# A change to a kernel

A Trainium2 kernel in raw Bass. Each change is traced through the code before it is run; then its result is given, and at the end why.

## The inputs

The reference program's inputs, by name, type and shape:

~~~text
r_dense_x: float32 [512, 128]
ids: int32 [512, 26]
tbl_0: float32 [1250, 128]
tbl_1: float32 [1250, 128]
tbl_2: float32 [1250, 128]
tbl_3: float32 [12500, 128]
tbl_4: float32 [125000, 128]
tbl_5: float32 [1000, 128]
tbl_6: float32 [1000, 128]
tbl_7: float32 [1000, 128]
tbl_8: float32 [1250, 128]
tbl_9: float32 [12500, 128]
tbl_10: float32 [1250, 128]
tbl_11: float32 [1250, 128]
tbl_12: float32 [1000, 128]
tbl_13: float32 [1250, 128]
tbl_14: float32 [1000, 128]
tbl_15: float32 [1250, 128]
tbl_16: float32 [1000, 128]
tbl_17: float32 [1250, 128]
tbl_18: float32 [1250, 128]
tbl_19: float32 [12500, 128]
tbl_20: float32 [1250, 128]
tbl_21: float32 [1000, 128]
tbl_22: float32 [1250, 128]
tbl_23: float32 [1250, 128]
tbl_24: float32 [1250, 128]
tbl_25: float32 [1250, 128]
W_top1: float32 [479, 512]
b_top1: float32 [512]
W_top2: float32 [512, 256]
b_top2: float32 [256]
W_top3: float32 [256, 1]
~~~

## The kernel

This version passes the check below.

~~~python
import numpy as np
from contextlib import ExitStack
import concourse.bass as bass
from concourse import mybir
F32 = mybir.dt.float32
BF16 = mybir.dt.bfloat16
I32 = mybir.dt.int32
I16 = mybir.dt.int16
ALU = mybir.AluOpType
ACT = mybir.ActivationFunctionType
P = 128
B = 512
D = 128
FEATURES = 26
ROWS = [1250, 1250, 1250, 12500, 125000, 1000, 1000, 1000, 1250, 12500, 1250, 1250, 1000,
        1250, 1000, 1250, 1000, 1250, 1250, 12500, 1250, 1000, 1250, 1250, 1250, 1250]
ONEHOT = [5, 6, 7, 12, 14]
GATHERED = [f for f in range(FEATURES) if f not in ONEHOT]
NG, NH = len(GATHERED), len(ONEHOT)
SLOTS = NG + NH + 1
SLOT_FEATURE = GATHERED + ONEHOT + [FEATURES]
PAD = 32
VH = 1000
HC = 8
HP = VH // HC
PARTS = 3
SG = P // NG
NGATHER = -(-B // SG)
STEP_SAMPLES = 2 * SG
STEPS = -(-B // STEP_SAMPLES)
GROUP = 4
PAIR = 2
UNITS = -(-STEPS // 2)
CQ = 7
XROWS = PAD - SLOTS
H1, H2 = 512, 256
C1, C2 = H1 // P, H2 // P
BN = 128
BLOCKS = B // BN
G_RING = 12
G_SEMS = 8
T_RING = 2
Z_RING = 3
WARM = 12
H_RING = 2
def gather_samples(g):
    return min(SG, B - g * SG)
def step_samples(k):
    return min(STEP_SAMPLES, B - k * STEP_SAMPLES)
def step_gathers(k):
    return [g for g in (2 * k, 2 * k + 1) if g < NGATHER]
def block_units(n):
    return -(-(n + 1) * BN // (2 * STEP_SAMPLES))
def columns(j):
    return min(CQ, SLOTS - j * CQ)
def tower(nc, table, gather_ids, gather_rows, hot_tables, hot_ids, x_t, x_rows, w1, b1, w2, b2, w3, out):
    with ExitStack() as ctx:
        def sb(name, shape, dt):
            return ctx.enter_context(nc.sbuf_tensor(name, shape, dt))
        def pb(name, shape, dt):
            return ctx.enter_context(nc.psum_tensor(name, shape, dt))
        def sem(name):
            return ctx.enter_context(nc.semaphore(name))
        ids_raw = sb("ids_raw", [SG * NG, NGATHER], I32)
        ids_rows = sb("ids_rows", [SG * NG, 2], F32)
        ids_clamped = sb("ids_clamped", [SG * NG, NGATHER], I32)
        row_ids = sb("row_ids", [SG * NG, NGATHER], I32)
        gathered = sb("gathered", [SG * NG, G_RING * 2, D], F32)
        identity = sb("identity", [P, P], F32)
        blank = sb("blank", [P, 512], BF16)
        hot_raw = sb("hot_raw", [HP, NH, B], I32)
        hot_clamped = sb("hot_clamped", [HP, NH, B], I16)
        chunk_row_i = sb("chunk_row_i", [HP, HC], I32)
        chunk_row = sb("chunk_row", [HP, HC], F32)
        tab = sb("tab", [HP, NH, HC * D], F32)
        part = sb("part", [HP, NH, PARTS, HC * D], BF16)
        mask = sb("mask", [HP, H_RING, HC, B], BF16)
        x_sb = sb("x_sb", [D, B], F32)
        emb = sb("emb", [D, B, PAD], F32)
        z = sb("z", [P, CQ, B], F32)
        w1_sb = sb("w1_sb", [P, CQ, H1], F32)
        w2_sb = sb("w2_sb", [P, C1, H2], F32)
        w3_sb = sb("w3_sb", [P, C2], F32)
        b1_sb = sb("b1_sb", [P, C1], F32)
        b2_sb = sb("b2_sb", [P, C2], F32)
        h1 = sb("h1", [P, C1, BN], F32)
        h2 = sb("h2", [P, C2, BN], F32)
        y = sb("y", [1, B], F32)
        p_t = pb("p_t", [P, T_RING, 512], F32)
        p_z = pb("p_z", [P, Z_RING, 512], F32)
        p_1 = pb("p_1", [P, 2, 512], F32)
        p_2 = pb("p_2", [P, 512], F32)
        ids_in = sem("ids_in")
        hot_ids_in = [sem(f"hot_ids_in{e}") for e in range(NH)]
        tab_in = [sem(f"tab_in{e}") for e in range(NH)]
        tab_half_in = sem("tab_half_in")
        x_in = sem("x_in")
        dense_in = sem("dense_in")
        blank_ready = sem("blank_ready")
        iota_done = sem("iota_done")
        zeroed = sem("zeroed")
        identity_ready = sem("identity_ready")
        ids_step = sem("ids_step")
        ids_ready = sem("ids_ready")
        gather_in = [sem(f"gather_in{i}") for i in range(G_SEMS)]
        chunk_row_ready = sem("chunk_row_ready")
        hot_ids_ready = sem("hot_ids_ready")
        mask_ready = sem("mask_ready")
        high_ready = sem("high_ready")
        rest_ready = sem("rest_ready")
        mid_ready = sem("mid_ready")
        low_ready = sem("low_ready")
        hot_done = sem("hot_done")
        hot_copied = sem("hot_copied")
        pad_ready = sem("pad_ready")
        x_copied = sem("x_copied")
        t_done = sem("t_done")
        t_copied = sem("t_copied")
        inter_done = sem("inter_done")
        z_low_copied = sem("z_low_copied")
        z_high_copied = sem("z_high_copied")
        z_pad_ready = sem("z_pad_ready")
        l1_done = sem("l1_done")
        h1_ready = sem("h1_ready")
        l2_done = sem("l2_done")
        h2_ready = sem("h2_ready")
        l3_done = sem("l3_done")
        y_ready = sem("y_ready")
        out_done = sem("out_done")
        N_DENSE = 9
        def copy_interactions(copy, u, quadrants, signal):
            steps = [k for k in (2 * u, 2 * u + 1) if k < STEPS]
            count = sum(step_samples(k) for k in steps) // GROUP
            first = 2 * u * STEP_SAMPLES
            for s in quadrants:
                src = p_z[32 * s:32 * s + SLOTS, u % Z_RING, 0:count * PAIR * SLOTS].rearrange("p (g c) -> p g c", g=count)
                for j in range(4):
                    dst = z[32 * j:32 * j + SLOTS, 0:columns(j), first:first + count * GROUP]
                    dst = dst.rearrange("p t (g s) -> p g t s", s=GROUP)
                    c = (s % PAIR) * SLOTS + j * CQ
                    last = copy(dst[:, :, :, s], src[:, :, c:c + columns(j)])
            last.then_inc(signal, 1)
        def half(h):
            return slice(h * HC * D // 2, (h + 1) * HC * D // 2)
        block = ctx.enter_context(nc.Block())
        @block.sync
        def _(sp):
            sp.dma_start(ids_raw[:], gather_ids).then_inc(ids_in, 16)
            sp.dma_start(hot_raw[:, 0, :], hot_ids[:, 0, :]).then_inc(hot_ids_in[0], 16)
            sp.dma_start(tab[:, 0, half(1)], hot_tables[0][:, half(1)]).then_inc(tab_half_in, 16)
            for e in range(1, NH):
                sp.dma_start(hot_raw[:, e, :], hot_ids[:, e, :]).then_inc(hot_ids_in[e], 16)
                sp.dma_start(tab[:, e, :], hot_tables[e]).then_inc(tab_in[e], 16)
            sp.dma_start(x_sb[:], x_t).then_inc(x_in, 16)
            sp.wait_ge(t_done, 5)
            for j in range(4):
                n = columns(j)
                sp.dma_start(z[32 * j + SLOTS:32 * j + PAD, 0:n, :], x_rows[j, :, 0:n, :]).then_inc(dense_in, 16)
            sp.dma_start(w1_sb[:], w1).then_inc(dense_in, 16)
            sp.dma_start(w2_sb[:], w2).then_inc(dense_in, 16)
            sp.dma_start(w3_sb[:], w3).then_inc(dense_in, 16)
            sp.dma_start(b1_sb[:], b1).then_inc(dense_in, 16)
            sp.dma_start(b2_sb[:], b2).then_inc(dense_in, 16)
            sp.wait_ge(y_ready, BLOCKS)
            sp.dma_start(out, y[:]).then_inc(out_done, 16)
            sp.wait_ge(out_done, 16)
        @block.gpsimd
        def _(pool):
            nc.gpsimd.iota(chunk_row_i[:], [[1, HC]], base=0, channel_multiplier=HC).then_inc(iota_done, 1)
            nc.gpsimd.memset(identity[:], 0.0).then_inc(zeroed, 1)
            pool.wait_ge(zeroed, 1)
            nc.gpsimd.affine_select(out=identity[:], in_=identity[:], compare_op=ALU.not_equal, fill=1.0,
                                    base=0, pattern=[[-1, P]], channel_multiplier=1).then_inc(identity_ready, 1)
            pool.wait_ge(ids_ready, 1)
            for k in range(STEPS):
                if k >= G_SEMS:
                    pool.wait_ge(gather_in[k % G_SEMS], 32 * (k // G_SEMS))
                if k >= G_RING:
                    pool.wait_ge(t_done, k - G_RING + 1)
                for g in step_gathers(k):
                    rows = gather_samples(g) * NG
                    nc.gpsimd.indirect_dma_start(
                        gathered[0:rows, g % (2 * G_RING), :], None, table,
                        bass.IndirectOffsetOnAxis(row_ids[0:rows, g:g + 1], 0)).then_inc(gather_in[k % G_SEMS], 16)
        @block.vector
        def _(dve):
            nc.vector.memset(blank[:], 0.0).then_inc(blank_ready, 1)
            dve.wait_ge(ids_in, 32)
            nc.vector.tensor_scalar(ids_clamped[:], ids_raw[:], 0.0, ids_rows[:, 0:1], ALU.max, ALU.min).then_inc(ids_step, 1)
            dve.wait_ge(ids_step, 1)
            nc.vector.tensor_scalar(row_ids[:], ids_clamped[:], ids_rows[:, 1:2], None, ALU.add).then_inc(ids_ready, 1)
            dve.wait_ge(iota_done, 1)
            nc.vector.tensor_copy(chunk_row[:], chunk_row_i[:]).then_inc(chunk_row_ready, 1)
            dve.wait_ge(chunk_row_ready, 1)
            def make_mask(e):
                dve.wait_ge(hot_ids_in[e], 16)
                nc.vector.tensor_scalar(hot_clamped[:, e, :], hot_raw[:, e, :], 0, VH - 1, ALU.max, ALU.min).then_inc(hot_ids_ready, 1)
                dve.wait_ge(hot_ids_ready, e + 1)
                if e >= H_RING:
                    dve.wait_ge(hot_done, e - H_RING + 1)
                for c in range(HC):
                    nc.vector.tensor_scalar(mask[:, e % H_RING, c, :], hot_clamped[:, e, :], chunk_row[:, c:c + 1],
                                            None, ALU.is_equal).then_inc(mask_ready, 1)
            def make_rest(e):
                for h in range(2):
                    dve.wait_ge(high_ready, 2 * e + h + 1)
                    nc.vector.tensor_tensor(tab[:, e, half(h)], tab[:, e, half(h)], part[:, e, 0, half(h)],
                                            ALU.subtract).then_inc(rest_ready, 1)
            def make_low(e):
                for h in range(2):
                    dve.wait_ge(mid_ready, 2 * e + h + 1)
                    nc.vector.tensor_tensor(part[:, e, 2, half(h)], tab[:, e, half(h)], part[:, e, 1, half(h)],
                                            ALU.subtract).then_inc(low_ready, 1)
            make_mask(0)
            make_rest(0)
            make_low(0)
            make_mask(1)
            for e in range(1, NH):
                make_rest(e)
                if e + 1 < NH:
                    make_mask(e + 1)
                make_low(e)
            nc.vector.memset(z[96:128, CQ - 1, :], 0.0).then_inc(z_pad_ready, 1)
            nc.vector.memset(emb[:, :, SLOTS:PAD], 0.0).then_inc(pad_ready, 1)
            def layer1_out(n, bank):
                if n >= 1:
                    dve.wait_ge(l2_done, n)
                dve.wait_ge(l1_done, 2 * n + bank + 1)
                for c in (2 * bank, 2 * bank + 1):
                    at = c % 2 * BN
                    last = nc.vector.tensor_scalar(h1[0:64, c, 0:BN], p_1[0:64, c // 2, at:at + BN],
                                                   b1_sb[0:64, c:c + 1], 0.0, ALU.add, ALU.max)
                last.then_inc(h1_ready, 1)
            dve.wait_ge(dense_in, 16 * N_DENSE)
            for what, i in ORDER:
                if what == "interact" and (i % 2 == 1 or i == STEPS - 1):
                    dve.wait_ge(inter_done, i // 2 + 1)
                    copy_interactions(nc.vector.tensor_copy, i // 2, (0, 1), z_low_copied)
                if what == "layer1" and i % 2 == 1:
                    layer1_out(i // C1, i % C1 // 2)
        @block.scalar
        def _(act):
            act.dma_start(ids_rows[:], gather_rows).then_inc(ids_in, 16)
            act.dma_start(tab[:, 0, half(0)], hot_tables[0][:, half(0)]).then_inc(tab_in[0], 16)
            def cut_high(e):
                act.wait_ge(tab_in[e], 16)
                for h in range(2):
                    if e == 0 and h == 1:
                        act.wait_ge(tab_half_in, 16)
                    nc.scalar.copy(part[:, e, 0, half(h)], tab[:, e, half(h)]).then_inc(high_ready, 1)
            def cut_mid(e):
                for h in range(2):
                    act.wait_ge(rest_ready, 2 * e + h + 1)
                    nc.scalar.copy(part[:, e, 1, half(h)], tab[:, e, half(h)]).then_inc(mid_ready, 1)
            def copy_hot(e):
                act.wait_ge(hot_done, e + 1)
                nc.scalar.copy(emb[:, :, NG + e], p_1[:, e % 2, :]).then_inc(hot_copied, 1)
            def copy_t(k):
                act.wait_ge(t_done, k + 1)
                n = step_samples(k)
                first = k * STEP_SAMPLES
                nc.scalar.copy(emb[:, first:first + n, 0:NG],
                               p_t[:, k % T_RING, 0:n * NG].rearrange("p (n f) -> p n f", f=NG)).then_inc(t_copied, 1)
            def layer1_out(n, bank):
                if n >= 1:
                    act.wait_ge(l2_done, n)
                act.wait_ge(l1_done, 2 * n + bank + 1)
                for c in (2 * bank, 2 * bank + 1):
                    at = c % 2 * BN
                    last = nc.scalar.activation(h1[64:128, c, 0:BN], p_1[64:128, c // 2, at:at + BN],
                                                ACT.Relu, bias=b1_sb[64:128, c:c + 1])
                last.then_inc(h1_ready, 1)
            def layer2_out(n):
                act.wait_ge(l2_done, n + 1)
                if n >= 1:
                    act.wait_ge(l3_done, n)
                for c in range(C2):
                    last = nc.scalar.activation(h2[:, c, 0:BN], p_2[:, c * BN:(c + 1) * BN],
                                                ACT.Relu, bias=b2_sb[:, c:c + 1])
                last.then_inc(h2_ready, 1)
            def layer3_out(n):
                act.wait_ge(l3_done, n + 1)
                nc.scalar.copy(y[:, n * BN:(n + 1) * BN], p_2[0:1, 0:BN]).then_inc(y_ready, 1)
            cut_high(0)
            cut_mid(0)
            cut_high(1)
            act.wait_ge(x_in, 16)
            nc.scalar.copy(emb[:, :, SLOTS - 1], x_sb[:]).then_inc(x_copied, 1)
            for what, i in transposes_first(ORDER):
                if what == "hot":
                    if i + 2 < NH:
                        cut_high(i + 2)
                    if i + 1 < NH:
                        cut_mid(i + 1)
                    copy_hot(i)
                if what == "transpose":
                    copy_t(i)
                if what == "interact" and (i % 2 == 1 or i == STEPS - 1):
                    if i == 1:
                        act.wait_ge(dense_in, 16 * N_DENSE)
                    u = i // 2
                    act.wait_ge(inter_done, u + 1)
                    copy_interactions(nc.scalar.copy, u, (2, 3), z_high_copied)
                if what == "layer1" and i % 2 == 1:
                    layer1_out(i // C1, i % C1 // 2)
                if what == "layer2":
                    layer2_out(i)
                if what == "layer3":
                    layer3_out(i)
        @block.tensor
        def _(pe):
            def one_hot(e):
                if e >= 2:
                    pe.wait_ge(hot_copied, e - 1)
                for i, ready in enumerate((high_ready, mid_ready, low_ready)):
                    for c in range(HC):
                        if c % (HC // 2) == 0:
                            pe.wait_ge(ready, 2 * e + c // (HC // 2) + 1)
                        if i == 0:
                            pe.wait_ge(mask_ready, e * HC + c + 1)
                        last = nc.tensor.matmul(p_1[:, e % 2, :], part[:, e, i, c * D:(c + 1) * D], mask[:, e % H_RING, c, :],
                                                start=(i == 0 and c == 0), stop=(i == PARTS - 1 and c == HC - 1))
                last.then_inc(hot_done, 1)
            def transpose(k):
                if k == 0:
                    pe.wait_ge(identity_ready, 1)
                pe.wait_ge(gather_in[k % G_SEMS], 16 * len(step_gathers(k)) + 32 * (k // G_SEMS))
                if k >= T_RING:
                    pe.wait_ge(t_copied, k - T_RING + 1)
                at = 0
                for g in step_gathers(k):
                    rows = gather_samples(g) * NG
                    last = nc.tensor.transpose(p_t[:, k % T_RING, at:at + rows], gathered[0:rows, g % (2 * G_RING), :],
                                               identity[0:rows, 0:rows])
                    at += rows
                last.then_inc(t_done, 1)
            def interact(k):
                if k == 0:
                    pe.wait_ge(hot_copied, NH)
                    pe.wait_ge(pad_ready, 1)
                    pe.wait_ge(x_copied, 1)
                u = k // 2
                if k % 2 == 0 and u >= Z_RING:
                    pe.wait_ge(z_low_copied, u - Z_RING + 1)
                    pe.wait_ge(z_high_copied, u - Z_RING + 1)
                pe.wait_ge(t_copied, k + 1)
                w = PAIR * SLOTS
                for g in range(step_samples(k) // GROUP):
                    at = (k % 2 * (STEP_SAMPLES // GROUP) + g) * w
                    for half in range(2):
                        first = k * STEP_SAMPLES + g * GROUP + half * PAIR
                        last = nc.tensor.matmul(p_z[64 * half:64 * half + 64, u % Z_RING, at:at + w],
                                                emb[:, first:first + PAIR, :], emb[:, first:first + PAIR, 0:SLOTS],
                                                start=True, stop=True)
                if k % 2 == 1 or k == STEPS - 1:
                    last.then_inc(inter_done, 1)
            def layer1(n, c):
                if c == 0:
                    pe.wait_ge(z_low_copied, block_units(n))
                    pe.wait_ge(z_high_copied, block_units(n))
                if n == 0 and c == 0:
                    pe.wait_ge(dense_in, 16 * N_DENSE)
                    pe.wait_ge(z_pad_ready, 1)
                if n >= 1 and c % 2 == 0:
                    pe.wait_ge(h1_ready, 4 * n - 2 + c)
                at = c % 2 * BN
                for t in range(CQ):
                    last = nc.tensor.matmul(p_1[:, c // 2, at:at + BN], w1_sb[:, t, c * P:(c + 1) * P],
                                            z[:, t, n * BN:(n + 1) * BN], start=(t == 0), stop=(t == CQ - 1))
                if c % 2 == 1:
                    last.then_inc(l1_done, 1)
            def layer2(n):
                pe.wait_ge(h1_ready, 4 * (n + 1))
                if n >= 1:
                    pe.wait_ge(y_ready, n)
                for m in range(C2):
                    for c in range(C1):
                        last = nc.tensor.matmul(p_2[:, m * BN:(m + 1) * BN], w2_sb[:, c, m * P:(m + 1) * P],
                                                h1[:, c, 0:BN], start=(c == 0), stop=(c == C1 - 1))
                last.then_inc(l2_done, 1)
            def layer3(n):
                pe.wait_ge(h2_ready, n + 1)
                for c in range(C2):
                    last = nc.tensor.matmul(p_2[0:1, 0:BN], w3_sb[:, c:c + 1], h2[:, c, 0:BN],
                                            start=(c == 0), stop=(c == C2 - 1))
                last.then_inc(l3_done, 1)
            pe.wait_ge(blank_ready, 1)
            for i in range(WARM):
                nc.tensor.matmul(p_2[:], blank[:, 0:P], blank[:], start=True, stop=True)
            for what, i in ORDER:
                if what == "hot":
                    one_hot(i)
                if what == "transpose":
                    transpose(i)
                if what == "interact":
                    interact(i)
                if what == "layer1":
                    layer1(i // C1, i % C1)
                if what == "layer2":
                    layer2(i)
                if what == "layer3":
                    layer3(i)
def order():
    now = START
    done = {}
    todo = []
    next_of = dict.fromkeys(TIMES, 0)
    last = {"transpose": STEPS, "interact": STEPS, "hot": NH, "layer1": BLOCKS * C1, "layer2": BLOCKS, "layer3": BLOCKS}
    def at(what, i):
        never = float("inf")
        if what == "transpose":
            return GATHER_START + GATHER_STEP * (i + 1)
        if what == "hot":
            return START
        if what == "interact":
            return max(done.get(("transpose", min(i + 1, STEPS - 1)), never), done.get(("hot", NH - 1), never) + COPY,
                       done.get(("transpose", i), never) + COPY)
        if what == "layer1":
            return done.get(("interact", min(2 * block_units(i // C1), STEPS) - 1), never) + 2 * COPY
        if what == "layer2":
            return done.get(("layer1", C1 * i + C1 - 1), never) + 2 * COPY
        return done.get(("layer2", i), never) + 2 * COPY
    while any(next_of[w] < last[w] for w in last):
        open_work = [(w, next_of[w]) for w in TIMES if next_of[w] < last[w]]
        ready = [x for x in open_work if at(*x) <= now]
        if not ready:
            now = min(at(*x) for x in open_work)
            continue
        what, i = ready[0]
        now += TIMES[what]
        done[what, i] = now
        next_of[what] += 1
        todo.append((what, i))
    return todo
def transposes_first(todo):
    todo = list(todo)
    for n in range(len(todo) - 1):
        if todo[n][0] == "interact" and todo[n + 1][0] == "transpose" and todo[n + 1][1] < STEPS - 1:
            todo[n], todo[n + 1] = todo[n + 1], todo[n]
    return todo
START, GATHER_START, GATHER_STEP, COPY = 6.5, 6.4, 2.08, 0.6
TIMES = {"transpose": 0.22, "interact": 0.48, "layer3": 0.5, "layer2": 1.8, "layer1": 1.5, "hot": 5.2}
ORDER = order()
def kernel(**inputs):
    import concourse.bacc as bacc
    from concourse.bass_utils import run_bass_kernel_spmd as run
    a = {name: np.asarray(v) for name, v in inputs.items()}
    ids = a["ids"]
    table = np.concatenate([a[f"tbl_{f}"] for f in GATHERED])
    padded = np.zeros((NGATHER * SG, NG), ids.dtype)
    padded[:B] = ids[:, GATHERED]
    gather_ids = padded.reshape(NGATHER, SG * NG).T
    rows = [ROWS[f] for f in GATHERED]
    first = [sum(rows[:i]) for i in range(NG)]
    gather_rows = np.array([[r - 1, s] for r, s in zip(rows, first)] * SG, np.float32)
    hot_tables = np.stack([a[f"tbl_{f}"].reshape(HP, HC * D) for f in ONEHOT])
    hot_ids = ids[:, ONEHOT].T
    x = a["r_dense_x"]
    w1 = np.zeros((4, PAD, CQ, H1), np.float32)
    x_rows = np.zeros((4, XROWS, CQ, B), np.float32)
    pair = {}
    for i in range(FEATURES + 1):
        for j in range(i + 1, FEATURES + 1):
            pair[i, j] = len(pair)
    for q in range(1, SLOTS):
        for p in range(q):
            w1[q // CQ, p, q % CQ] = a["W_top1"][pair[tuple(sorted((SLOT_FEATURE[p], SLOT_FEATURE[q])))]]
    for d in range(D):
        c, r = divmod(d, XROWS)
        w1[c // CQ, SLOTS + r, c % CQ] = a["W_top1"][len(pair) + d]
        x_rows[c // CQ, r, c % CQ] = x[:, d]
    arrays = {
        "table": table,
        "gather_ids": gather_ids,
        "gather_rows": gather_rows,
        "hot_tables": hot_tables,
        "hot_ids": hot_ids.reshape(1, NH * B),
        "x_t": x.T,
        "x_rows": x_rows,
        "w1": w1.reshape(P, CQ, H1),
        "b1": a["b_top1"].reshape(C1, P).T,
        "w2": a["W_top2"].reshape(C1, P, H2).transpose(1, 0, 2),
        "b2": a["b_top2"].reshape(C2, P).T,
        "w3": a["W_top3"].reshape(C2, P).T,
    }
    arrays = {f"in_{name}": np.ascontiguousarray(v) for name, v in arrays.items()}
    nc = bacc.Bacc("TRN2", target_bir_lowering=False, num_devices=1)
    args = {name[3:]: nc.dram_tensor(name, v.shape, mybir.dt.from_np(v.dtype), kind="ExternalInput").ap()
            for name, v in arrays.items()}
    args["hot_ids"] = args["hot_ids"].rearrange("o (e b) -> (o e) b", e=NH).partition_broadcast(HP)
    out = nc.dram_tensor("out_y", (1, B), F32, kind="ExternalOutput").ap()
    tower(nc, out=out, **args)
    result = run(nc, [arrays], core_ids=[0]).results[0]["out_y"]
    return result.reshape(B, 1)
~~~

## The check

Each version is built for the chip and then run in the instruction-level simulator with its race detector on. The run must end, and the outputs must be finite and agree with the reference within bounds. A version can fail by a data race, a semaphore race, a deadlock, NaN or inf, wrong values, a read of memory that it has not written, or a refusal by the build. The simulator fills memory that was never written with NaN and refuses most reads of bytes that still belong to an earlier tile. The race detector takes semaphore waits and drains, with what follows from them, as order. Queue order serves between TensorE's matmuls and transposes, except in the row-tile case below; on another engine it does not order a compute instruction's write after an earlier compute instruction's read, whatever the distance. It also counts as data races, when nothing orders them, two engines on one PSUM bank and 32-partition quadrant, reads included; two matmuls from different row tiles of one tiling mode into one bank and quadrant; and two Pool instructions in which different Q7 cores both read or both write the same 16 partitions, the cores being counted from each operand's start partition. A wait on an engine's compute instruction covers its earlier compute instructions. Most reads of SBUF or PSUM bytes last written under another tensor's name are refused, padding included.

## Change 1, to the kernel above

~~~diff
--- before.py
+++ after.py
@@ -35,8 +35,9 @@
 XROWS = PAD - SLOTS
 H1, H2 = 512, 256
 C1, C2 = H1 // P, H2 // P
-BN = 128
-BLOCKS = B // BN
+BN = 160
+BLOCKS = -(-B // BN)
+TAIL = B - (BLOCKS - 1) * BN
 G_RING = 12
 G_SEMS = 8
 T_RING = 2
@@ -49,11 +50,13 @@
     return min(STEP_SAMPLES, B - k * STEP_SAMPLES)
 def step_gathers(k):
     return [g for g in (2 * k, 2 * k + 1) if g < NGATHER]
+def block_samples(n):
+    return min(BN, B - n * BN)
 def block_units(n):
-    return -(-(n + 1) * BN // (2 * STEP_SAMPLES))
+    return -(-min((n + 1) * BN, B) // (2 * STEP_SAMPLES))
 def columns(j):
     return min(CQ, SLOTS - j * CQ)
-def tower(nc, table, gather_ids, gather_rows, hot_tables, hot_ids, x_t, x_rows, w1, b1, w2, b2, w3, out):
+def tower(nc, table, gather_ids, gather_rows, hot_tables, hot_ids, x_t, x_rows, w1, w2, b2, w3, out):
     with ExitStack() as ctx:
         def sb(name, shape, dt):
             return ctx.enter_context(nc.sbuf_tensor(name, shape, dt))
@@ -81,9 +84,9 @@
         w1_sb = sb("w1_sb", [P, CQ, H1], F32)
         w2_sb = sb("w2_sb", [P, C1, H2], F32)
         w3_sb = sb("w3_sb", [P, C2], F32)
-        b1_sb = sb("b1_sb", [P, C1], F32)
         b2_sb = sb("b2_sb", [P, C2], F32)
         h1 = sb("h1", [P, C1, BN], F32)
+        tail_rows = sb("tail_rows", [P, P], F32)
         h2 = sb("h2", [P, C2, BN], F32)
         y = sb("y", [1, B], F32)
         p_t = pb("p_t", [P, T_RING, 512], F32)
@@ -121,13 +124,16 @@
         z_high_copied = sem("z_high_copied")
         z_pad_ready = sem("z_pad_ready")
         l1_done = sem("l1_done")
+        tail_done = sem("tail_done")
+        tail_rows_ready = sem("tail_rows_ready")
+        tail_turned = sem("tail_turned")
         h1_ready = sem("h1_ready")
         l2_done = sem("l2_done")
         h2_ready = sem("h2_ready")
         l3_done = sem("l3_done")
         y_ready = sem("y_ready")
         out_done = sem("out_done")
-        N_DENSE = 9
+        N_DENSE = 8
         def copy_interactions(copy, u, quadrants, signal):
             steps = [k for k in (2 * u, 2 * u + 1) if k < STEPS]
             count = sum(step_samples(k) for k in steps) // GROUP
@@ -159,7 +165,6 @@
             sp.dma_start(w1_sb[:], w1).then_inc(dense_in, 16)
             sp.dma_start(w2_sb[:], w2).then_inc(dense_in, 16)
             sp.dma_start(w3_sb[:], w3).then_inc(dense_in, 16)
-            sp.dma_start(b1_sb[:], b1).then_inc(dense_in, 16)
             sp.dma_start(b2_sb[:], b2).then_inc(dense_in, 16)
             sp.wait_ge(y_ready, BLOCKS)
             sp.dma_start(out, y[:]).then_inc(out_done, 16)
@@ -226,18 +231,24 @@
                 if n >= 1:
                     dve.wait_ge(l2_done, n)
                 dve.wait_ge(l1_done, 2 * n + bank + 1)
-                for c in (2 * bank, 2 * bank + 1):
-                    at = c % 2 * BN
-                    last = nc.vector.tensor_scalar(h1[0:64, c, 0:BN], p_1[0:64, c // 2, at:at + BN],
-                                                   b1_sb[0:64, c:c + 1], 0.0, ALU.add, ALU.max)
-                last.then_inc(h1_ready, 1)
-            dve.wait_ge(dense_in, 16 * N_DENSE)
+                nc.vector.tensor_scalar(h1[0:64, 2 * bank:2 * bank + 2, :],
+                                        p_1[0:64, bank, 0:2 * BN].rearrange("p (c n) -> p c n", c=2),
+                                        0.0, None, ALU.max).then_inc(h1_ready, 1)
+            def tail_out():
+                dve.wait_ge(tail_done, 1)
+                nc.vector.tensor_scalar(tail_rows[:], p_1[:, 0, 0:P], 0.0, None, ALU.max).then_inc(tail_rows_ready, 1)
+                dve.wait_ge(tail_turned, 1)
+                dve.wait_ge(l2_done, BLOCKS - 1)
+                nc.vector.tensor_copy(h1[0:64, :, 0:TAIL],
+                                      p_1[0:64, 1, 0:P].rearrange("p (c n) -> p c n", c=C1)[:, :, 0:TAIL]).then_inc(h1_ready, 1)
             for what, i in ORDER:
                 if what == "interact" and (i % 2 == 1 or i == STEPS - 1):
                     dve.wait_ge(inter_done, i // 2 + 1)
                     copy_interactions(nc.vector.tensor_copy, i // 2, (0, 1), z_low_copied)
                 if what == "layer1" and i % 2 == 1:
                     layer1_out(i // C1, i % C1 // 2)
+                if what == "tail":
+                    tail_out()
         @block.scalar
         def _(act):
             act.dma_start(ids_rows[:], gather_rows).then_inc(ids_in, 16)
@@ -265,22 +276,27 @@
                 if n >= 1:
                     act.wait_ge(l2_done, n)
                 act.wait_ge(l1_done, 2 * n + bank + 1)
-                for c in (2 * bank, 2 * bank + 1):
-                    at = c % 2 * BN
-                    last = nc.scalar.activation(h1[64:128, c, 0:BN], p_1[64:128, c // 2, at:at + BN],
-                                                ACT.Relu, bias=b1_sb[64:128, c:c + 1])
-                last.then_inc(h1_ready, 1)
+                nc.scalar.activation(h1[64:128, 2 * bank:2 * bank + 2, :],
+                                     p_1[64:128, bank, 0:2 * BN].rearrange("p (c n) -> p c n", c=2),
+                                     ACT.Relu).then_inc(h1_ready, 1)
+            def tail_out():
+                act.wait_ge(tail_turned, 1)
+                act.wait_ge(l2_done, BLOCKS - 1)
+                nc.scalar.copy(h1[64:128, :, 0:TAIL],
+                               p_1[64:128, 1, 0:P].rearrange("p (c n) -> p c n", c=C1)[:, :, 0:TAIL]).then_inc(h1_ready, 1)
             def layer2_out(n):
                 act.wait_ge(l2_done, n + 1)
                 if n >= 1:
                     act.wait_ge(l3_done, n)
+                size = block_samples(n)
                 for c in range(C2):
-                    last = nc.scalar.activation(h2[:, c, 0:BN], p_2[:, c * BN:(c + 1) * BN],
+                    last = nc.scalar.activation(h2[:, c, 0:size], p_2[:, c * BN:c * BN + size],
                                                 ACT.Relu, bias=b2_sb[:, c:c + 1])
                 last.then_inc(h2_ready, 1)
             def layer3_out(n):
                 act.wait_ge(l3_done, n + 1)
-                nc.scalar.copy(y[:, n * BN:(n + 1) * BN], p_2[0:1, 0:BN]).then_inc(y_ready, 1)
+                size = block_samples(n)
+                nc.scalar.copy(y[:, n * BN:n * BN + size], p_2[0:1, 0:size]).then_inc(y_ready, 1)
             cut_high(0)
             cut_mid(0)
             cut_high(1)
@@ -288,11 +304,13 @@
             nc.scalar.copy(emb[:, :, SLOTS - 1], x_sb[:]).then_inc(x_copied, 1)
             for what, i in transposes_first(ORDER):
                 if what == "hot":
-                    if i + 2 < NH:
-                        cut_high(i + 2)
-                    if i + 1 < NH:
-                        cut_mid(i + 1)
-                    copy_hot(i)
+                    e, i = divmod(i, PARTS)
+                    if i == 0 and e + 1 < NH:
+                        cut_mid(e + 1)
+                    if i == 1 and e + 2 < NH:
+                        cut_high(e + 2)
+                    if i == PARTS - 1:
+                        copy_hot(e)
                 if what == "transpose":
                     copy_t(i)
                 if what == "interact" and (i % 2 == 1 or i == STEPS - 1):
@@ -303,24 +321,26 @@
                     copy_interactions(nc.scalar.copy, u, (2, 3), z_high_copied)
                 if what == "layer1" and i % 2 == 1:
                     layer1_out(i // C1, i % C1 // 2)
+                if what == "tail":
+                    tail_out()
                 if what == "layer2":
                     layer2_out(i)
                 if what == "layer3":
                     layer3_out(i)
         @block.tensor
         def _(pe):
-            def one_hot(e):
-                if e >= 2:
+            def one_hot(e, i):
+                if e >= 2 and i == 0:
                     pe.wait_ge(hot_copied, e - 1)
-                for i, ready in enumerate((high_ready, mid_ready, low_ready)):
-                    for c in range(HC):
-                        if c % (HC // 2) == 0:
-                            pe.wait_ge(ready, 2 * e + c // (HC // 2) + 1)
-                        if i == 0:
-                            pe.wait_ge(mask_ready, e * HC + c + 1)
-                        last = nc.tensor.matmul(p_1[:, e % 2, :], part[:, e, i, c * D:(c + 1) * D], mask[:, e % H_RING, c, :],
-                                                start=(i == 0 and c == 0), stop=(i == PARTS - 1 and c == HC - 1))
-                last.then_inc(hot_done, 1)
+                for c in range(HC):
+                    if c % (HC // 2) == 0:
+                        pe.wait_ge((high_ready, mid_ready, low_ready)[i], 2 * e + c // (HC // 2) + 1)
+                    if i == 0:
+                        pe.wait_ge(mask_ready, e * HC + c + 1)
+                    last = nc.tensor.matmul(p_1[:, e % 2, :], part[:, e, i, c * D:(c + 1) * D], mask[:, e % H_RING, c, :],
+                                            start=(i == 0 and c == 0), stop=(i == PARTS - 1 and c == HC - 1))
+                if i == PARTS - 1:
+                    last.then_inc(hot_done, 1)
             def transpose(k):
                 if k == 0:
                     pe.wait_ge(identity_ready, 1)
@@ -369,19 +389,32 @@
                                             z[:, t, n * BN:(n + 1) * BN], start=(t == 0), stop=(t == CQ - 1))
                 if c % 2 == 1:
                     last.then_inc(l1_done, 1)
+            def tail():
+                pe.wait_ge(z_low_copied, UNITS)
+                pe.wait_ge(z_high_copied, UNITS)
+                pe.wait_ge(h1_ready, 4 * (BLOCKS - 1))
+                for t in range(CQ):
+                    for c in range(C1):
+                        last = nc.tensor.matmul(p_1[32 * c:32 * c + TAIL, 0, 0:P], z[:, t, B - TAIL:B],
+                                                w1_sb[:, t, c * P:(c + 1) * P], start=(t == 0), stop=(t == CQ - 1))
+                last.then_inc(tail_done, 1)
+                pe.wait_ge(tail_rows_ready, 1)
+                nc.tensor.transpose(p_1[:, 1, 0:P], tail_rows[:], identity[:]).then_inc(tail_turned, 1)
             def layer2(n):
-                pe.wait_ge(h1_ready, 4 * (n + 1))
+                pe.wait_ge(h1_ready, 4 * (n + 1) if n < BLOCKS - 1 else 4 * n + 2)
                 if n >= 1:
                     pe.wait_ge(y_ready, n)
+                size = block_samples(n)
                 for m in range(C2):
                     for c in range(C1):
-                        last = nc.tensor.matmul(p_2[:, m * BN:(m + 1) * BN], w2_sb[:, c, m * P:(m + 1) * P],
-                                                h1[:, c, 0:BN], start=(c == 0), stop=(c == C1 - 1))
+                        last = nc.tensor.matmul(p_2[:, m * BN:m * BN + size], w2_sb[:, c, m * P:(m + 1) * P],
+                                                h1[:, c, 0:size], start=(c == 0), stop=(c == C1 - 1))
                 last.then_inc(l2_done, 1)
             def layer3(n):
                 pe.wait_ge(h2_ready, n + 1)
+                size = block_samples(n)
                 for c in range(C2):
-                    last = nc.tensor.matmul(p_2[0:1, 0:BN], w3_sb[:, c:c + 1], h2[:, c, 0:BN],
+                    last = nc.tensor.matmul(p_2[0:1, 0:size], w3_sb[:, c:c + 1], h2[:, c, 0:size],
                                             start=(c == 0), stop=(c == C2 - 1))
                 last.then_inc(l3_done, 1)
             pe.wait_ge(blank_ready, 1)
@@ -389,13 +422,15 @@
                 nc.tensor.matmul(p_2[:], blank[:, 0:P], blank[:], start=True, stop=True)
             for what, i in ORDER:
                 if what == "hot":
-                    one_hot(i)
+                    one_hot(i // PARTS, i % PARTS)
                 if what == "transpose":
                     transpose(i)
                 if what == "interact":
                     interact(i)
                 if what == "layer1":
                     layer1(i // C1, i % C1)
+                if what == "tail":
+                    tail()
                 if what == "layer2":
                     layer2(i)
                 if what == "layer3":
@@ -405,23 +440,26 @@
     done = {}
     todo = []
     next_of = dict.fromkeys(TIMES, 0)
-    last = {"transpose": STEPS, "interact": STEPS, "hot": NH, "layer1": BLOCKS * C1, "layer2": BLOCKS, "layer3": BLOCKS}
+    count = {"transpose": STEPS, "interact": STEPS, "hot": NH * PARTS, "layer1": (BLOCKS - 1) * C1, "tail": 1,
+             "layer2": BLOCKS, "layer3": BLOCKS}
     def at(what, i):
-        never = float("inf")
+        def end(*piece):
+            return done.get(piece, float("inf"))
         if what == "transpose":
-            return GATHER_START + GATHER_STEP * (i + 1)
+            return max(GATHER_START + GATHER_STEP * (i + 1), FIRST_GATHER)
         if what == "hot":
             return START
         if what == "interact":
-            return max(done.get(("transpose", min(i + 1, STEPS - 1)), never), done.get(("hot", NH - 1), never) + COPY,
-                       done.get(("transpose", i), never) + COPY)
+            return max(end("transpose", min(i + 1, STEPS - 1)), end("transpose", i) + COPY, end("hot", NH * PARTS - 1) + COPY)
         if what == "layer1":
-            return done.get(("interact", min(2 * block_units(i // C1), STEPS) - 1), never) + 2 * COPY
+            return end("interact", min(2 * block_units(i // C1), STEPS) - 1) + 2 * COPY
+        if what == "tail":
+            return max(end("interact", STEPS - 1), end("layer1", (BLOCKS - 1) * C1 - 1)) + COPY
         if what == "layer2":
-            return done.get(("layer1", C1 * i + C1 - 1), never) + 2 * COPY
-        return done.get(("layer2", i), never) + 2 * COPY
-    while any(next_of[w] < last[w] for w in last):
-        open_work = [(w, next_of[w]) for w in TIMES if next_of[w] < last[w]]
+            return (end("tail", 0) if i == BLOCKS - 1 else end("layer1", C1 * i + C1 - 1)) + 2 * COPY
+        return end("layer2", i) + 2 * COPY
+    while any(next_of[w] < count[w] for w in count):
+        open_work = [(w, next_of[w]) for w in TIMES if next_of[w] < count[w]]
         ready = [x for x in open_work if at(*x) <= now]
         if not ready:
             now = min(at(*x) for x in open_work)
@@ -438,8 +476,8 @@
         if todo[n][0] == "interact" and todo[n + 1][0] == "transpose" and todo[n + 1][1] < STEPS - 1:
             todo[n], todo[n + 1] = todo[n + 1], todo[n]
     return todo
-START, GATHER_START, GATHER_STEP, COPY = 6.5, 6.4, 2.08, 0.6
-TIMES = {"transpose": 0.22, "interact": 0.48, "layer3": 0.5, "layer2": 1.8, "layer1": 1.5, "hot": 5.2}
+START, FIRST_GATHER, GATHER_START, GATHER_STEP, COPY = 6.5, 14.5, 6.4, 2.08, 0.6
+TIMES = {"transpose": 0.22, "interact": 0.48, "layer3": 0.6, "layer2": 2.2, "tail": 3.0, "layer1": 1.9, "hot": 1.73}
 ORDER = order()
 def kernel(**inputs):
     import concourse.bacc as bacc
@@ -469,6 +507,9 @@
         c, r = divmod(d, XROWS)
         w1[c // CQ, SLOTS + r, c % CQ] = a["W_top1"][len(pair) + d]
         x_rows[c // CQ, r, c % CQ] = x[:, d]
+    c, r = divmod(D, XROWS)
+    w1[c // CQ, SLOTS + r, c % CQ] = a["b_top1"]
+    x_rows[c // CQ, r, c % CQ] = 1
     arrays = {
         "table": table,
         "gather_ids": gather_ids,
@@ -478,7 +519,6 @@
         "x_t": x.T,
         "x_rows": x_rows,
         "w1": w1.reshape(P, CQ, H1),
-        "b1": a["b_top1"].reshape(C1, P).T,
         "w2": a["W_top2"].reshape(C1, P, H2).transpose(1, 0, 2),
         "b2": a["b_top2"].reshape(C2, P).T,
         "w3": a["W_top3"].reshape(C2, P).T,
~~~

### Trace

1. The hunks in order.
 - Constants: `BN = 160`, `BLOCKS = 4`, `TAIL = 512 - 480 = 32`. New `block_samples`; `block_units` clamps at B.
 - `b1` and `b1_sb` go; `tail_rows` [128,128] F32 comes. New semaphores are `tail_done`, `tail_rows_ready` and `tail_turned`; `N_DENSE = 8`.
 - Vector: `layer1_out` is one instruction per bank, the `dense_in` wait is removed, `tail_out` is added.
 - Scalar: the same `layer1_out` change and a `tail_out`; sized layer 2 and 3; hot work cut into three pieces.
 - PE: `one_hot(e, i)`, `tail()`, and new thresholds and sizes in `layer2` and `layer3`.
 - `order()`: pieces of hot, a `"tail"` kind, new ready times and durations.
 - Host: the bias goes into a free row of `w1`, with ones in `x_rows`.

2. Bias row. XROWS = 5, so `divmod(128, 5)` is (25, 3). This names quadrant 3, row 27+3 = 30, column 4. The last x entry, d = 127, is (25, 2), so the row is free. The DMA for j = 3 loads columns 0 to 5, which includes column 4. The bias is added once per sample, and the count of DMAs is 4 x_rows + w1, w2, w3, b2 = 8. Both agree.

3. Does the removed vector wait on `dense_in` leave a read open? The vector no longer reads `b1_sb`. Its z writes cover rows 32j to 32j+26, and the DMAs write rows 32j+27 to 32j+31. The memset of z[96:128, 6] lies outside the six columns loaded for j = 3. PE still waits 128 on `dense_in` before layer1(0,0), and scalar waits before its first interaction copy. No overlap appears.

4. Layer 1 shapes. Each bank takes columns 0:160 and 160:320, within 512. The view [64,2,160] matches `h1[:, 2*bank:2*bank+2, :]`. Blocks 0, 1, 2 read z up to sample 480 and need 7, 14 and 20 units. Each block yields 4 increments of `h1_ready`, 12 in all.
 The threshold 4n-2 for n = 1 is 2, which vector alone could meet if layer2(0) did not come first. The simulated order puts block 1 after interact 27, near time 66.7, while layer2(0), with its wait for 4, is emitted about 20 earlier. The wait is covered.

5. Tail data. `p_1[32*c:32*c+32, 0, 0:128]` takes z[:, t, 480:512] as stationary and 128 columns of w1 as moving. The outputs start at 0, 32, 64, 96, legal column tiles, and K is 128, so no two row tiles meet. Four groups are open in one bank. The Trainium skill's PSUM page says groups in different quadrants of one bank are independent, so each start clears only its own bits.
 The wait for `h1_ready` 12 covers all earlier readers of banks 0 and 1. After the transpose, column 32c+s of partition j holds feature 128c+j, and the c = 4 view gives [64,4,32]. `tail_rows` is wholly written before its read. Numerically the tail is right.

6. Hot pieces. The scalar sequence is `cut_mid(e+1)` at piece 0, `cut_high(e+2)` at piece 1 and `copy_hot(e)` at piece 2. For `cut_mid(2)` at hot (1,0), vector must pass `make_mask(2)`, which needs `hot_done` 1, met by the finished hot 0; it must also pass `make_low(1)`, fed by `cut_mid(1)` at hot (0,0). `cut_mid(4)` at (3,0) needs `hot_done` 3, already issued. `start` and `stop` fall on the first and last matmul over the three pieces, and transposes between them go to `p_t`. No cycle here.

7. Does the new ORDER keep the waits satisfiable near the end? The list is simulated from interact 39.
 - Transpose 40 may start at 6.4 + 2.08*41 = 91.68 and ends at 91.90; interact 39 ends at 92.38. Layer1(2,0) is ready at 93.58 and ends at 95.48.
 - Transpose 41 ends 95.70, interact 40 ends 96.18, transpose 42 ends 96.40, interact 41 ends 96.88. Interact 42 is ready only at 97.00, so layer1(2,1) goes first and ends 98.78. Interact 42 ends 99.26.
 - Layer1(2,2) ends 101.16 and layer1(2,3) ends 103.06.

8. From 103.06 nothing is ready. Tail is ready at max(99.26, 103.06) + 0.6 = 103.66, and layer2(2) at 103.06 + 1.2 = 104.26. Tail is emitted and ends at 106.66. Layer2(2) follows and ends at 108.86.
 Now layer3(2) is ready at 108.86 + 1.2 = 110.06. Layer2(3) depends only on `end("tail", 0)` and is ready at 106.66 + 1.2 = 107.86, already past. So layer2(3) is emitted before layer3(2). The tail of ORDER is tail, layer2(2), layer2(3), layer3(2), layer3(3).

9. Is tail ahead of layer2(2) harmful in itself? Both `tail_out` bodies wait for `l2_done` 3. Of what the `tail_out` bodies signal, PE's `tail()` needs only `tail_rows_ready`, which vector signals before that wait. PE then reaches layer2(2), with `h1_ready` 12 and `y_ready` 2 met, and gives `l2_done` 3. No cycle at this point; the h1 copies then bring `h1_ready` to 14.

10. PE then runs layer2(3): `pe.wait_ge(h1_ready, 14)` passes, then `pe.wait_ge(y_ready, n)` asks for 3. `y_ready` is incremented only in `layer3_out`, once per block, so 3 needs `layer3_out(2)`. That one begins with `act.wait_ge(l3_done, 3)`, whose third increment comes from PE's layer3(2), behind the blocked wait on the same in-order queue.
 Scalar walks the same list and stops in `layer2_out(3)` on `l2_done` 4, after serving `layer2_out(2)`. PE therefore waits on its own later instruction. In the old code layer2(3) followed four layer1 pieces of block 3, which gave layer3(2) time to be placed first.

11. Could different chip timing avoid this? ORDER is a constant list computed in Python, so every schedule meets it. The margin is 107.86 against 108.86 for readiness and 110.06 for layer3(2), far from a rounding tie.

12. Remaining: `y` columns 480:512 and `p_2` columns 160:192 fit. Rows of `h2` are sized alike on both sides. The final SP wait for `y_ready` 4 cannot be met either. No operand illegal for its engine was found, nor a race before the stall. The forecast is a hang with PE held at `y_ready` 3 in layer2(3).

Verdict before the run: it deadlocks (chance of passing: 3 in 100).

### Result

The version deadlocked.

~~~text
DeadlockException: Deadlock detected!
simulate(): machine quiescent with 40 timeline(s) still parked — deadlock:
  Core 0: ACT waits for PE, PE waits for ACT.
  Core 0: ACT is stuck at I-1110 (EventSemaphore, just before kernel.py:293): l2_done (Sem150) is 3 and must be >= 4. PE I-2009 (Matmult, kernel.py:410) would add 1, but comes 7 instructions after I-2002, where PE is stu
~~~

## Trying a fix

Step 10 found it: ACT at I-1110 holds `l2_done` at 3, below 4. PE's I-2009 would add one, behind I-2002, likely the `y_ready` 3 wait; the message is cut there. `order()` must make layer2(i) await layer3(i-1), as the `y_ready` wait already demands for every block.

~~~diff
--- before.py
+++ after.py
@@ -457,5 +457,6 @@
             return max(end("interact", STEPS - 1), end("layer1", (BLOCKS - 1) * C1 - 1)) + COPY
         if what == "layer2":
-            return (end("tail", 0) if i == BLOCKS - 1 else end("layer1", C1 * i + C1 - 1)) + 2 * COPY
+            inputs = (end("tail", 0) if i == BLOCKS - 1 else end("layer1", C1 * i + C1 - 1)) + 2 * COPY
+            return max(inputs, end("layer3", i - 1) + COPY) if i else inputs
         return end("layer2", i) + 2 * COPY
     while any(next_of[w] < count[w] for w in count):
~~~

By the trace's times, layer3(2) is placed at 110.06 and ends at 110.66, so layer2(3) is ready at 111.26 and follows it on PE and scalar alike. Earlier blocks should keep their places, as their layer3 ends long before. No wait or count changes. The remaining risk is the last block: its `h1` copies, `p_2` reuse and final `y` columns run for the first time. Chance of passing: 91 in 100.

The patched version passed the check.

The run confirms the new place of layer3(2) and the last block in the simulator; the patched version was not run on a chip. The patch cures the fault and adds no order that `y_ready` did not already demand. Delaying the tail past layer2(2) is another place (not run). The cause's "every block" should exclude layer2(0), by `if n >= 1`. The forecast's "for the first time" is false for both `h1` copies: ACT had passed `tail_out`, and with `l2_done` at 3 every wait in vector's `tail_out` was met too. With ACT past `tail_out`, only the `y_ready` wait in layer2(3) still depended on ACT, which bears out the reading of I-2002.

## Why change 1 failed

The deciding rule comes from the code: a semaphore wait whose increment depends, here through ACT, on an instruction later on the same queue, behind that wait, is never met. A chip would hang too, since ORDER is fixed before the build. Before the change, the last layer2 waited in the list for the last block's layer1 pieces, which came after all interactions, long after the preceding layer3.

The trace in hindsight. The trace's forecast was right. Steps 8 and 10 decided it. The times of steps 7 and 8 recount exactly. Step 4's do not: interact 27 ends near 67.4, layer1(1,0) is ready near 68.6, and layer2(0) is placed near 57.0, so about 12 earlier and not 20; its conclusion that the wait is covered stands.

Step 10 is false in one remark: four layer1 pieces of block 3 "gave layer3(2) time to be placed first". In the passing kernel block 2 ends at sample 384 and needs interactions only up to 31. Its layer1 pieces end at 85.74 and layer3(2) is placed before about 92, while transpose 42 cannot start before 95.84. Layer3(2) thus preceded all of block 3's layer1.

The patched version's pass supports, in the simulator, the closures on the packed tail groups and the bias row, whose code the patch leaves unchanged.

To carry over. When a generated issue order gets a new piece, a moved block boundary or new times, check that the list it yields keeps every semaphore dependence of the emitted code, here layer2(n) on layer3(n-1) through `y_ready`: either the ready times include it, or the list is followed through its last entries.
